# A change to a kernel

A Trainium2 kernel in raw Bass. Each change is traced through the code before it is run; then its result is given, and at the end why.

## The inputs

From the reference program:

~~~python
kernel_name = 'mk_pixart_resid_d1_seqx_r4_b2ca75'
~~~

The reference program's inputs, by name, type and shape:

~~~text
x: float32 [2, 1024, 256]
cond_1024: float32 [2, 256]
ctx_1024: float32 [2, 77, 256]
L0_xcond_attn1_wq: float32 [256, 1024]
L0_xcond_attn1_wk: float32 [256, 1024]
L0_xcond_attn1_wv: float32 [256, 1024]
L0_xcond_attn1_wo: float32 [1024, 256]
L0_xcond_attn1_bo: float32 [256]
L0_xcond_attn2_wq: float32 [256, 1024]
L0_xcond_attn2_wk: float32 [256, 1024]
L0_xcond_attn2_wv: float32 [256, 1024]
L0_xcond_attn2_wo: float32 [1024, 256]
L0_xcond_attn2_bo: float32 [256]
L0_xcond_ff_w1: float32 [256, 2048]
L0_xcond_ff_b1: float32 [2048]
L0_xcond_ff_w2: float32 [1024, 256]
L0_xcond_ff_b2: float32 [256]
L0_xcond_norm1_w: float32 [256, 512]
L0_xcond_norm1_b: float32 [512]
L0_xcond_norm2_w: float32 [256, 512]
L0_xcond_norm2_b: float32 [512]
L0_xcond_norm3_w: float32 [256, 512]
L0_xcond_norm3_b: float32 [512]
L0_ffn_w1: float32 [1024, 256]
L0_ffn_b1: float32 [1024]
L0_ffn_w2: float32 [256, 1024]
L0_ffn_b2: float32 [256]
~~~

## The kernel

This version passes the check below. Parts that the changes do not touch are left out, as marked.

~~~python
from collections import namedtuple
from contextlib import ExitStack
import concourse.bass as bass
from concourse import mybir
ALU = mybir.AluOpType
ACT = mybir.ActivationFunctionType
AX_X = mybir.AxisListType.X
F32 = mybir.dt.float32
F16 = mybir.dt.float16
BF16 = mybir.dt.bfloat16
P = 128
B, S, D = 2, 1024, 256
CTX = 77
H, DH = 16, 64
INNER = H * DH
F = 1024
KC = D // P
TPB = S // P
NT = B * TPB
NP = H // 2
FC = F // P
HALF = 512
TPH = HALF // P
VW = 2 * DH + 1
VP = VW + 1
WS = 64.0
RING = 4
SUM_AT = 5
CREDIT = 2
UNITS = B * NP
# ... lines 31 to 36 left out
FLOOR = 1e-5 * EPS ** 0.5
SCALE = DH ** -0.5
# ... lines 39 to 64 stand in the diff
SELF_RESTS = (14,)
CROSS_UNIT = (
# ... lines 67 to 75 left out
Step = namedtuple("Step", "kind ai g what c bank after no")
class Attention:
    def __init__(self, ai, name, keys):
        self.ai, self.name, self.keys = ai, name, keys
        self.ks = min(keys, P)
        self.kt = keys // self.ks
        self.kpc = min(self.kt, 2)
        self.groups = self.kt // self.kpc
        self.chunks = 4 * self.groups
        self.k_parts, self.v_tiles, self.max_parts = (2, 4, 2) if self.kt > 1 else (1, 1, 1)
        self.qk_items = 2 + self.k_parts
# ... lines 87 to 93 stand in the diff
        if g == 0 and self.kt > 1:
# ... lines 95 to 102 stand in the diff
        if self.kt > 1:
            return c not in SELF_RESTS if g < UNITS - 1 else bool(c % 2)
# ... lines 105 to 109 left out
class Schedule:
    def __init__(self, AT):
        self.AT, self.steps, self.last = AT, [], {}
        self.turn, self.outer, self.items = 0, 0, [0, 0]
        self.outer_banks = (2,)
    def bank(self, inner):
        if inner:
            self.turn += 1
            return (self.turn - 1) % 2
        self.outer += 1
        return self.outer_banks[self.outer % len(self.outer_banks)]
# ... lines 121 to 127 stand in the diff
        if bank is not None:
            self.last[bank] = step
        self.steps.append(step)
        return step
    def proj(self, ai, b, half, t, bank=None):
        return self.add("proj", ai, 8 * b + 4 * half + 3, (b, half, t), None, bank)
    def norm(self, kind, n, bank=None):
        return self.add(kind, 0, n, bank=bank)
    def extras(self, ai, g, c):
        tile = 2 * (g % 4)
        if ai == 0:
# ... lines 139 to 148 left out
            else:
                for t, slots in ((0, (4, 6, 8, 8, 9)), (1, (9, 11, 12, 12, 13))):
                    if c == slots[0]:
                        self.proj(0, 0, 1, tile + t)
                    for kind, slot in zip(("norm", "normT", "hi", "lo"), slots[1:]):
                        if c == slot:
                            self.norm(kind, NT + tile + t)
# ... lines 156 to 162 stand in the diff
        if g == 1 and c in (2, 4, 6, 8):
            self.add("split_low", what=c // 2 - 1, c=3)
        if (g, c) in ((14, 8), (14, 11), (15, 1)):
            self.add("split", c={8: 4, 11: 5, 1: 6}[c])
    def self_unit(self, a, g):
        stage = g // 4
# ... lines 169 to 180 stand in the diff
                    self.proj(0, g // 8 if kind == "projA" else 0, int(kind == "projB"), tile)
                elif stage == 0:
                    self.norm(kind if kind == "norm1" else kind[:-1], TPB + tile)
                else:
                    self.norm(kind, NT + tile)
    def cross_unit(self, a, g, first_max):
        for kind, *at in CROSS_UNIT:
# ... lines 188 to 191 left out
            elif kind == "proj":
                ai, b, half = (1, g // 8, 0) if g // 4 % 2 else (0, 1, 1) if g < 8 else (1, 0, 1)
# ... lines 194 to 197 left out
            elif kind in ("scores", "rest", "values"):
                v, c = g + at[0] // a.chunks, at[0] % a.chunks
                if 0 <= v < UNITS:
# ... lines 201 to 213 stand in the diff
            cut = 0 if c == a.chunks else (len(todo) + 1) // 2
            for v, what in todo[:cut]:
# ... lines 216 to 253 stand in the diff
        def first_item(kind, i, bank):
            self.add("item", 0, 0, (kind, i), bank=bank)
# ... lines 256 to 270 left out
        self.add("setup", what="tokens")
        self.add("setup", what="embed")
# ... lines 273 to 286 stand in the diff
                         7: [(1, ("q", 1))], 8: [(1, ("k", 0))], 9: [(0, n[0][0])], 10: [(0, n[0][1]), (0, n[1][0])],
# ... lines 288 to 296 stand in the diff
        for g in range(UNITS):
# ... lines 298 to 305 left out
    def program(self, engine):
        lags = SELF_LAGS.get(engine, {}), LAGS.get(engine, {})
        at = self.self_at, self.cross_at
# ... lines 309 to 331 left out
def build(nc, x, cond, ctx_in, w, out):
    AT = [Attention(0, "self", S), Attention(1, "cross", CTX)]
# ... lines 334 to 338 left out
    with es:
        def sb(name, shape, dt):
            return es.enter_context(nc.sbuf_tensor(name, shape, dt))
        def ps(name, shape, dt=F32):
            return es.enter_context(nc.psum_tensor(name, shape, dt))
# ... lines 344 to 349 left out
        HB = sb("head_operands", [P, 2, 2, 4, S], F16)
        ST = sb("qk_pairs", [P, 4, S], F16)
        VB = sb("values", [P, 2, TPB, 2, VP], F16)
        E = sb("exps", [P, RING, 1024], F32)
# ... lines 354 to 357 left out
        STk = sb("ctx_keys", [P, 2, 2, 80], F16)
        mx = sb("maxes", [P, 2, TPB, 2], F32)
        nm = sb("neg_max", [P, 2, TPB], F32)
        nmT = sb("neg_max_rows", [TPB, 2, P], F16)
        bias = sb("bias_rows", [P, 4, D], F32)
        ctxT = sb("ctxT", [P, 2, KC, B, 80], F16)
        identf = sb("identf", [P, P], F32)
# ... lines 365 to 368 left out
        fcol = sb("ff_b1_cols", [P, 16], F32)
        acol = sb("ff_b1_cols_ws", [P, FC], F32)
# ... lines 371 to 396 left out
        fbr = E[0:16, RING - 1, 0:P]
        nbr = stage[0:B, 0, 0:3 * 512].rearrange("b (i n) -> b i n", i=3)
        cst = stage[0:CTX, 1, 0:B * D].rearrange("s (b d) -> s b d", b=B)
# ... lines 400 to 409 left out
        stage4 = stage[:, :, :].rearrange("p a b -> p (a b)").rearrange("p (i n) -> p i n", i=RING)
        free_hb = HB[:, :, :, :, :].rearrange("p a b c d -> p (a b c d)")
# ... lines 412 to 422 stand in the diff
        w_loaded = [sem(f"w_loaded{i}") for i in range(4)]
        cond_loaded, norm1_loaded, small_loaded = sem("cond_loaded"), sem("norm1_loaded"), sem("small_loaded")
        stage_loaded = [sem(f"stage_loaded{i}") for i in range(2)]
        zeroed, cleared, warm = sem("zeroed"), sem("cleared"), sem("warm")
        consts = sem("consts")
        cond_T, cond_cols = sem("cond_T"), sem("cond_cols")
        emb_mm, emb_add, emb_rows, emb_T, cols_ready = (
            sem("emb_mm"), sem("emb_add"), sem("emb_rows"), sem("emb_T"), sem("cols_ready"))
        ctx_T, ctx_hi, ctx_ready = sem("ctx_T"), sem("ctx_hi"), sem("ctx_ready")
# ... lines 432 to 436 left out
        hT_T, hT_hi, hT_full, hT_done = sem("hT_T"), sem("hT_hi"), sem("hT_full"), sem("hT_done")
# ... lines 438 to 481 left out
        def hbuf(i, n=1):
            src = stage4 if i < NT - TPH else E
# ... lines 484 to 487 left out
        def consumed(st):
            if st.kind == "proj":
# ... lines 490 to 495 stand in the diff
            if kind == "v":
# ... lines 497 to 510 left out
        def queries(a, g, which):
            r = which + (0 if a.kt > 1 else 2 * (g % 2))
            return ST[:, r, :]
        def keys(a, g, which):
            return ST[:, 2 + which, :] if a.kt > 1 else STk[:, g % 2, which, :]
# ... lines 516 to 520 left out
        def _(sp):
# ... lines 522 to 534 left out
            for i in (1, 2):
                sp.dma_start(nw[:, i, :, :], w[f"norm{i + 1}_w"].rearrange("(k p) n -> p k n", p=P)).then_inc(small_loaded, 16)
                sp.dma_start(nbr[:, i, :], w[f"norm{i + 1}_b"].partition_broadcast(B)).then_inc(small_loaded, 16)
            sp.dma_start(cst, ctx_in.rearrange("b s d -> s b d")).then_inc(small_loaded, 16)
            sp.dma_start(fbr[:, :], w["ff_b1"].rearrange("(c p) -> c p", p=P)).then_inc(small_loaded, 16)
            for i, n in enumerate(("attn1_bo", "attn2_bo", "ff_b2", "ffn_b2")):
                sp.dma_start(bias[:, i, :], w[n].partition_broadcast(P)).then_inc(small_loaded, 16)
            load(raw[:, 3, :], "attn1_wo", FC, w_loaded[3])
            def restack(ai, g):
# ... lines 544 to 567 stand in the diff
                    load(stage[:, 0, :], "attn2_wv", KC, stage_loaded[0])
                elif n == 5:
                    load(stage[:, 1, :], "attn2_wo", FC, stage_loaded[1])
                elif n == 7:
                    for i in range(2):
                        sp.dma_start(stage[:, i, :], w["ff_w1"][i * P:(i + 1) * P, :]).then_inc(stage_loaded[i], 16)
# ... lines 574 to 579 left out
            for a in AT:
                for semaphore in a.sem.heads:
                    sp.sem_inc(semaphore, CREDIT)
# ... lines 583 to 588 stand in the diff
                    sp.wait_ge(ctx_T, 1)
                    sp.wait_ge(emb_rows, 4)
                    load(stage[:, 0, :], "attn2_wq", KC, stage_loaded[0])
                    load(stage[:, 1, :], "attn2_wk", KC, stage_loaded[1])
            s = AT[1].sem
            sp.wait_ge(s.scores, AT[1].chunks * (UNITS - 1))
            sp.wait_ge(s.rows[1], 16 * UNITS + CREDIT)
# ... lines 596 to 603 left out
            for f in finished:
                sp.wait_ge(f, 16 * (NT // 2))
        @block.tensor
        def _(pe):
            mm, tr = nc.tensor.matmul, nc.tensor.transpose
            pe.wait_ge(consts, 2)
            pe.wait_ge(cond_loaded, 16)
# ... lines 611 to 617 stand in the diff
                last.then_inc(emb_mm, 1)
            def columns(i, m):
                for c in range(4):
                    last = tr(m[:, i * 8 + c * 2:i * 8 + c * 2 + 2], emb[:, i, c * P:(c + 1) * P], identf[0:B, 0:B])
                return last
# ... lines 623 to 625 left out
            pe.wait_ge(emb_rows, 2)
            columns(0, M_[1]).then_inc(emb_T, 1)
            pe.wait_ge(cols_ready, 1)
# ... lines 629 to 645 stand in the diff
                for k in range(KC):
                    last = tr(ITEM[bank][:, k * P:(k + 1) * P], nrm[:, n % 2, k * P:(k + 1) * P], identf[:, :])
                last.then_inc(hT_T, 1)
            def project(ai, b, half, t, g, bank):
                s = AT[ai].sem
                if t % TPH < 2:
                    pe.wait_ge(s.o, CREDIT + 2 * g + t // TPH + 1)
# ... lines 653 to 661 left out
            def item(ai, g, what, m):
                a, s, kind = AT[ai], AT[ai].sem, what[0]
                b, hp, par = g // NP, g % NP, g % 2
# ... lines 665 to 681 left out
                elif kind == "v":
                    if g == 0:
                        pe.wait_ge(split_done, 7 if ai else 3)
                    for i in range(a.v_tiles):
                        for n_, (wh, xh) in enumerate(PASSES):
                            for c in range(KC):
                                o = b * S + (what[1] * a.v_tiles + i) * P
                                lhs = hT[:, xh, c, o:o + P] if ai == 0 else ctxT[:, xh, c, b, 0:CTX]
# ... lines 690 to 742 stand in the diff
                on_pool, count = a.rests(g, c)
                pe.wait_ge(s.rest_p if on_pool else s.rest_v, count)
                if ai == 1 and (g, c) == (0, 0):
                    pe.wait_ge(AT[0].sem.summed, CREDIT + 4 * UNITS)
                if gr == 0:
                    pe.wait_ge(s.summed, CREDIT + 4 * g + h * 2 + half - (a.kt == 1))
                if c == 0:
                    pe.wait_ge(s.v, a.v_items * (g + 1))
                slot = c % RING
                eb = E[0:a.ks, slot, :].bitcast(BF16).rearrange("p (n two) -> p n two", two=2)[:, :, 1]
                for q in range(TPH):
                    o = outs(a, c)[:, q * (DH + 1):(q + 1) * (DH + 1)]
                    for j in range(a.kpc):
                        kt = gr * a.kpc + j
# ... lines 757 to 763 left out
            def piece(st):
                if st.after:
                    pe.wait_ge(*consumed(st.after))
                if st.kind == "item":
                    item(st.ai, st.g, st.what, ITEM[st.bank])
                elif st.kind == "proj":
# ... lines 770 to 777 stand in the diff
                    setup(st.what)
# ... lines 779 to 781 left out
            pe.wait_ge(AT[1].sem.exps, CREDIT + AT[1].chunks * UNITS)
            pe.wait_ge(AT[1].sem.summed, CREDIT + 4 * UNITS)
# ... lines 784 to 963 left out
        def _(act):
            A = nc.scalar.activation
# ... lines 966 to 969 left out
            A(warmed[:, :], epsc[:, :], ACT.Copy).then_inc(warm, 1)
            def split_hi_part(n):
                dst, src, loaded, count = split_parts(n, 0)
                act.wait_ge(loaded, count)
                A(dst, src, ACT.Copy, scale=WS).then_inc(split_hi, 1)
# ... lines 975 to 981 stand in the diff
                A(raw[:, n, :], raw[:, n, :], ACT.Copy, scale=WS).then_inc(w_scaled, 1)
# ... lines 983 to 994 left out
            def item(ai, g, what, m, n_item):
                a, s, kind, par = AT[ai], AT[ai].sem, what[0], g % 2
# ... lines 997 to 999 left out
                if kind in ("q", "k"):
# ... lines 1001 to 1008 left out
                    A(dst[:, what[1] * HALF:what[1] * HALF + wid], m[:, 0:wid],
                      ACT.Copy, scale=1 / WS).then_inc(s.qk_hi, 1)
                elif kind == "v":
                    n = a.v_tiles
                    A(VB[0:a.ks, par, what[1] * n:(what[1] + 1) * n, :, DH:2 * DH],
                      m[0:a.ks, 0:n * P].rearrange("p (t h d) -> p t h d", h=2, d=DH),
# ... lines 1015 to 1025 stand in the diff
                    if batch and hp % 4 == 0:
                        act.wait_ge(proj_done, (2 * (batch - 1) + hp // 4 + 1) * TPB)
# ... lines 1028 to 1040 stand in the diff
                elif st.kind == "scores":
                    exps(st.ai, st.g, st.c)
# ... lines 1043 to 1244 left out
        def _(pool):
# ... lines 1246 to 1253 left out
            G.memset(identb[:, :], 0.0).then_inc(cleared, 1)
            pool.wait_ge(cleared, 2)
            for m in (identf, identb):
                G.affine_select(out=m[:, :], in_=m[:, :], compare_op=ALU.not_equal, fill=1.0, base=0,
                                pattern=[[-1, P]], channel_multiplier=1).then_inc(consts, 1)
            pool.wait_ge(consts, 2)
# ... lines 1260 to 1271 stand in the diff
            def rstd(n, par, ready):
                pool.wait_ge(ready, n + 1)
                G.tensor_tensor(ve[:, par:par + 1], mv[:, par, 1:2], epsc[:, :], ALU.add).then_inc(eps_done, 1)
                pool.wait_ge(eps_done, n + 1)
                G.tensor_tensor(rs[:, par:par + 1], ve[:, par:par + 1], mhalf[:, :], ALU.pow).then_inc(rstd_done, 1)
# ... lines 1277 to 1308 left out
            def setup(what):
# ... lines 1310 to 1319 left out
            pool.wait_ge(cleared, 10)
            for g in (0, 1):
                token_rstd(g)
# ... lines 1323 to 1329 stand in the diff
                                    ALU.subtract).then_inc(s.rest_p, 1)
# ... lines 1331 to 1455 left out
        def _(dve):
            V = nc.vector
            dve.wait_ge(consts, 2)
            def split(n):
                lo, src = split_parts(n, 1)[:2]
# ... lines 1461 to 1463 left out
            def statistics(n, src):
                par = n % 2
# ... lines 1466 to 1477 left out
            def normalise(n):
                par = n % 2
# ... lines 1480 to 1483 left out
            def token_stats(i):
# ... lines 1485 to 1489 left out
                    V.bn_stats(out=xst[:, t, :], in_=xr[:, i + t, :]).then_inc(x_stat, 1)
# ... lines 1491 to 1497 stand in the diff
                    V.tensor_tensor(emb[:, j, :], embedded[j], nbr[:, j, :], ALU.add).then_inc(emb_add, 1)
                dve.wait_ge(emb_add, i + n)
                V.tensor_scalar(emb[:, i:i + n, 0:D], emb[:, i:i + n, 0:D], 1.0, None, ALU.add).then_inc(emb_rows, 2)
            def columns(i, n, m):
                V.tensor_copy(ncol[:, i:i + n, :, :].rearrange("p i c b -> p (i c b)"), m[:, 8 * i:8 * (i + n)]).then_inc(cols_ready, 1)
            def setup(what):
# ... lines 1504 to 1510 left out
                elif what == "rows":
# ... lines 1512 to 1525 stand in the diff
            token_stats(0)
# ... lines 1527 to 1529 left out
            dve.wait_ge(emb_T, 1)
# ... lines 1531 to 1533 left out
            def h_full(n, m):
                par, norm, b = n % 2, n // NT, n % NT // TPB
# ... lines 1536 to 1541 left out
            def item(ai, g, what, m, n_item):
                a, s, kind, par = AT[ai], AT[ai].sem, what[0], g % 2
                if kind in ("q", "k"):
                    dve.wait_ge(s.qk_hi, a.qk_no(g, what) + 1)
                    wid = HALF if kind == "q" or ai == 0 else CTX
                    at = queries if kind == "q" else keys
                    sl = slice(what[1] * HALF, what[1] * HALF + wid)
                    V.scalar_tensor_tensor(out=at(a, g, 1)[:, sl], in0=m[:, 0:wid], scalar=1 / WS, in1=at(a, g, 0)[:, sl],
                                           op0=ALU.mult, op1=ALU.subtract).then_inc(s.qk, 1)
                elif kind == "v":
                    dve.wait_ge(s.v_hi, a.v_items * g + what[1] + 1)
                    n = a.v_tiles
                    src = m[0:a.ks, 0:n * P].rearrange("p (t d) -> p t d", d=DH)
                    vb = VB[0:a.ks, par, what[1] * n:(what[1] + 1) * n, :, :].rearrange("p t h c -> p (t h) c")
# ... lines 1556 to 1568 stand in the diff
                    if a.max_no(what) % a.max_items == a.max_items - 1:
                        if ai == 1 and g == 0:
                            dve.wait_ge(AT[0].sem.row, CREDIT + 2 * UNITS)
                        dve.wait_ge(s.row, CREDIT + 2 * g + h - 1)
                        dve.wait_ge(s.maxed, 2 * a.max_items * g + a.max_no(what) + 1)
                        V.tensor_reduce(nm[:, h, :], mx[:, h, :, 0:a.max_parts], AX_X, ALU.max,
                                        negate=True).then_inc(s.negmax, 1)
# ... lines 1576 to 1578 left out
                    V.tensor_tensor(ot[:, 1, :], m[:, :], ot[:, 0, :], ALU.subtract).then_inc(s.o, 1)
# ... lines 1580 to 1586 stand in the diff
                                    ALU.subtract).then_inc(s.rest_v, 1)
            def sums(ai, g, c):
                a, s = AT[ai], AT[ai].sem
                h, half, gr = a.chunk(c)
# ... lines 1591 to 1894 left out
~~~

## The check

Each version is built for the chip and then run in the instruction-level simulator with its race detector on. The run must end, and the outputs must be finite and agree with the reference within bounds. A version can fail by a data race, a semaphore race, a deadlock, NaN or inf, wrong values, a read of memory that it has not written, or a refusal by the build. The simulator fills memory that was never written with NaN and refuses most reads of bytes that still belong to an earlier tile. The race detector takes semaphore waits and drains, with what follows from them, as order. Queue order serves between TensorE's matmuls and transposes, except in the row-tile case below; on another engine it does not order a compute instruction's write after an earlier compute instruction's read, whatever the distance. It also counts as data races, when nothing orders them, two engines on one PSUM bank and 32-partition quadrant, reads included; two matmuls from different row tiles of one tiling mode into one bank and quadrant; and two Pool instructions in which different Q7 cores both read or both write the same 16 partitions, the cores being counted from each operand's start partition. A wait on an engine's compute instruction covers its earlier compute instructions. Most reads of SBUF or PSUM bytes last written under another tensor's name are refused, padding included.

## Change 1, to the kernel above

~~~diff
--- before.py
+++ after.py
@@ -39,26 +39,23 @@
 QS, QM, KH, KL = range(4)
 Q_HI, Q_LO, K_HI, K_LO = range(4)
 SELF_UNIT = (
-    ("max", 0, 1, 8), ("scores", 1), ("rest", 0), ("max", 0, 1, 9), ("q", 1, 0), ("max", 0, 1, 10), ("slot", 0),
-    ("rest", 1), ("scores", 2), ("values", 0), ("rest", 2), ("q", 1, 1), ("scores", 3), ("max", 0, 1, 11),
-    ("slot", 1), ("slot", 2), ("values", 1), ("k", 1, 0), ("scores", 4), ("scores", 5), ("k", 1, 1),
-    ("max", 0, 1, 12), ("rest", 3), ("max", 0, 1, 13), ("values", 2), ("rest", 4), ("rest", 5), ("scores", 6),
-    ("max", 0, 1, 14), ("norm1", 0), ("slot", 3), ("max", 0, 1, 15), ("projB", 0), ("rest", 6), ("values", 3),
-    ("row", 0, 1), ("rest", 7), ("v", 1, 0), ("slot", 4), ("scores", 7), ("slot", 5), ("values", 4),
-    ("normT1", 0), ("values", 5), ("max", 1, 0, 0), ("max", 1, 0, 1), ("values", 6), ("scores", 8),
-    ("max", 1, 0, 2), ("norm", 0), ("hi1", 0), ("slot", 6), ("max", 1, 0, 3), ("v", 1, 1), ("scores", 9),
-    ("rest", 8), ("max", 1, 0, 4), ("max", 1, 0, 5), ("values", 7), ("normT", 0), ("slot", 7), ("projA", 0),
-    ("max", 1, 0, 6), ("lo1", 0), ("slot", 8), ("rest", 9), ("norm1", 1), ("hi", 0), ("scores", 10),
-    ("max", 1, 0, 7), ("values", 8), ("rest", 10), ("lo", 0), ("max", 1, 0, 8), ("scores", 11),
-    ("max", 1, 0, 9), ("hi1", 1), ("max", 1, 0, 10), ("projB", 1), ("slot", 9), ("values", 9),
-    ("max", 1, 0, 11), ("normT1", 1), ("scores", 12), ("rest", 11), ("max", 1, 0, 12), ("max", 1, 0, 13),
-    ("slot", 10), ("projA", 1), ("lo1", 1), ("values", 10), ("norm", 1), ("max", 1, 0, 14), ("rest", 12),
-    ("values", 11), ("normT", 1), ("hi", 1), ("slot", 11), ("slot", 12), ("scores", 13), ("max", 1, 0, 15),
-    ("scores", 14), ("slot", 13), ("rest", 13), ("max", 1, 1, 0), ("row", 1, 0), ("values", 12),
-    ("max", 1, 1, 1), ("lo", 1), ("rest", 14), ("scores", 15), ("values", 13), ("rest", 15), ("max", 1, 1, 2),
-    ("max", 1, 1, 3), ("slot", 14), ("out", 0, 0), ("scores", 16), ("max", 1, 1, 4), ("values", 14),
-    ("max", 1, 1, 5), ("values", 15), ("max", 1, 1, 6), ("max", 1, 1, 7), ("slot", 15), ("out", 0, 1),
-    ("slot", 16))
+    ("max", 0, 6), ("scores", 2), ("scores", 3), ("rest", 0), ("q", 1, 0), ("slot", 0), ("rest", 1),
+    ("scores", 4), ("scores", 5), ("values", 0), ("max", 0, 7), ("rest", 2), ("q", 1, 1), ("scores", 6),
+    ("scores", 7), ("row", 0, 1), ("slot", 1), ("slot", 2), ("values", 1), ("k", 1, 0), ("scores", 8),
+    ("scores", 9), ("scores", 10), ("scores", 11), ("k", 1, 1), ("rest", 3), ("values", 2), ("rest", 4),
+    ("rest", 5), ("scores", 12), ("scores", 13), ("norm1", 0), ("slot", 3), ("projB", 0), ("rest", 6),
+    ("values", 3), ("rest", 7), ("v", 1, 0), ("slot", 4), ("scores", 14), ("scores", 15), ("slot", 5),
+    ("values", 4), ("normT1", 0), ("values", 5), ("max", 1, 0), ("values", 6), ("scores", 16), ("scores", 17),
+    ("norm", 0), ("hi1", 0), ("slot", 6), ("v", 1, 1), ("scores", 18), ("scores", 19), ("rest", 8),
+    ("max", 1, 1), ("values", 7), ("normT", 0), ("slot", 7), ("projA", 0), ("lo1", 0), ("slot", 8), ("rest", 9),
+    ("norm1", 1), ("hi", 0), ("scores", 20), ("scores", 21), ("values", 8), ("rest", 10), ("lo", 0),
+    ("max", 1, 2), ("scores", 22), ("scores", 23), ("hi1", 1), ("projB", 1), ("slot", 9), ("values", 9),
+    ("max", 1, 3), ("normT1", 1), ("scores", 24), ("scores", 25), ("rest", 11), ("slot", 10), ("projA", 1),
+    ("lo1", 1), ("values", 10), ("norm", 1), ("rest", 12), ("values", 11), ("normT", 1), ("hi", 1),
+    ("slot", 11), ("slot", 12), ("scores", 26), ("scores", 27), ("max", 1, 4), ("scores", 28), ("scores", 29),
+    ("slot", 13), ("rest", 13), ("row", 1, 0), ("values", 12), ("lo", 1), ("rest", 14), ("scores", 30),
+    ("scores", 31), ("values", 13), ("rest", 15), ("max", 1, 5), ("slot", 14), ("out", 0, 0), ("scores", 32),
+    ("scores", 33), ("values", 14), ("values", 15), ("slot", 15), ("out", 0, 1), ("slot", 16))
 SELF_LAGS = {"POOL": {"proj": 5, "norm1": 2, "lo": 1},
              "ACT": {"scores": -1, "row": 1, "hi": 2, "q": -2},
              "DVE": {"rest": -3, "v": -1, "k": 2}}
@@ -87,7 +84,8 @@
         self.restacked = ("k", self.k_parts - 1)
         self.restack_dmas = 3 if self.kt > 1 else 4
         self.v_items = self.kt // self.v_tiles
-        self.max_items = 2 * TPH * 2 if self.kt > 1 else 2
+        self.subs = self.kpc
+        self.max_items = TPH if self.kt > 1 else 2
     def qk_no(self, g, what):
         kind, i = what
         order = [("q", 0), ("q", 1), ("k", 0), ("k", 1)]
@@ -95,8 +93,7 @@
             order = [("q", 0), ("k", 0), ("q", 1), ("k", 1)]
         return self.qk_items * g + order.index(what)
     def max_no(self, what):
-        _, h, t, kh = what
-        return h * self.max_items + (t * 2 + kh if self.kt > 1 else t)
+        return what[1] if self.kt > 1 else what[1] * self.max_items + what[2]
     def chunk(self, c):
         return c // (2 * self.groups), (c // self.groups) % 2, c % self.groups
     def rest_on_pool(self, g, c):
@@ -121,7 +118,9 @@
     def add(self, kind, ai=0, g=0, what=None, c=None, bank=None):
         if kind == "item":
             self.items[ai] += 1
-            bank = bank or self.bank(what[0] in ("max", "row"))
+            if what[0] == "max" and ai == 0:
+                bank = 5
+            bank = bank or self.bank(ai == 1 and what[0] in ("max", "row"))
         elif kind in ("proj", "normT") and bank is None:
             bank = self.bank(kind == "normT" and len(self.outer_banks) > 1)
         step = Step(kind, ai, g, what, c, bank, self.last.get(bank), self.items[ai])
@@ -156,7 +155,7 @@
             self.notes(g, c)
             if late:
                 for v, what in self.boundary.get(c, ()):
-                    self.add("item", 1, v, what)
+                    self.add("item", 1, v, what, bank=3 if what[0] in ("max", "row") else None)
     def notes(self, g, c):
         if (g, c) in ((0, 2), (1, 2)):
             self.add("setup", what="tokens8" if g == 0 else "tokens12")
@@ -169,12 +168,12 @@
         pieces = {0: ("norm1", "normT1", "hi1", "lo1"), 2: ("projB", "norm", "normT", "hi", "lo")}.get(stage, ("projA",))
         for kind, *at in SELF_UNIT:
             if kind in ("scores", "rest", "values"):
-                self.add(kind, 0, g + at[0] // a.chunks, c=at[0] % a.chunks)
+                n = a.chunks * (a.subs if kind == "scores" else 1)
+                self.add(kind, 0, g + at[0] // n, c=at[0] % n)
             elif kind == "slot":
                 self.notes(g, at[0])
             elif kind in ("q", "k", "v", "row", "out", "max"):
-                what = (kind, at[1]) if kind != "max" else ("max", at[1], at[2] // 2, at[2] % 2)
-                self.add("item", 0, g + at[0], what)
+                self.add("item", 0, g + at[0], (kind, at[1]))
             elif kind in pieces:
                 tile = 2 * (g % 4) + at[0]
                 if kind[:4] == "proj":
@@ -201,13 +200,16 @@
                     self.add(kind, 1, v, c=c)
             elif 0 <= g + at[0] < UNITS:
                 self.add("item", 1, g + at[0], first_max[at[1]][at[2]] if kind == "max" else (kind, at[1]))
+    def scores(self, g, c):
+        for j in range(2):
+            self.add("scores", 0, g, c=2 * c + j)
     def unit(self, a, g, slots):
         ai = a.ai
         for c in range(a.chunks + 1):
             if c + 1 < a.chunks:
-                self.add("scores", ai, g, c=c + 1)
-            elif c + 1 == a.chunks and g + 1 < UNITS and a.kt > 1:
-                self.add("scores", ai, g + 1, c=0)
+                self.scores(g, c + 1)
+            elif c + 1 == a.chunks and g + 1 < UNITS:
+                self.scores(g + 1, 0)
             if c < a.chunks:
                 self.add("rest", ai, g, c=c)
             todo = [(g + du, what) for du, what in slots[c] if 0 <= g + du < UNITS]
@@ -216,38 +218,27 @@
                 self.add("item", ai, v, what)
             if c >= 1:
                 self.add("values", ai, g, c=c - 1)
-            for k, (v, what) in enumerate(todo[cut:]):
-                if c == a.chunks and a.kt == 1 and g + 1 < UNITS and k == len(todo) - cut - 1:
-                    self.add("scores", ai, g + 1, c=0)
+            for v, what in todo[cut:]:
                 self.add("item", ai, v, what)
-            if c == a.chunks and a.kt == 1 and g + 1 < UNITS and not todo:
-                self.add("scores", ai, g + 1, c=0)
             self.extras(ai, g, c)
     def attention(self):
         a, x = self.AT
-        m = [[("max", h, t, kh) for t in range(2 * TPH) for kh in range(2)] for h in range(2)]
         slots = [[] for _ in range(a.chunks + 1)]
         def put(table, slot, du, *items):
             table[slot] += [(du, i) for i in items]
-        k = 8
-        for i, n in enumerate((2, 1, 2, 1, 2)):
-            put(slots, i, 0, *m[1][k:k + n])
-            k += n
-        first = [[(0, i) for i in m[1][3 * c:3 * c + 3]] for c in range(5)] + [[(0, m[1][15])], [(0, ("row", 1))]]
-        first += [[] for _ in range(a.chunks - 6)]
-        put(slots, 5, 0, ("row", 1))
+        for i, t in ((0, 6), (1, 7)):
+            put(slots, i, 0, ("max", t))
+        put(slots, 2, 0, ("row", 1))
+        first = [[(0, ("max", 4)), (0, ("max", 5))], [(0, ("max", 6)), (0, ("max", 7))], [(0, ("row", 1))]]
+        first += [[] for _ in range(a.chunks - 2)]
         own = [len(s) for s in slots]
         for i, what in enumerate([("q", 0), ("q", 1), ("k", 0), ("k", 1)]):
             put(slots, i, 1, what)
-        k = 0
-        for i, n in ((6, 2), (7, 2), (8, 3), (9, 2), (10, 3), (11, 2), (12, 2)):
-            put(slots, i, 1, *m[0][k:k + n])
-            k += n
+        for i, t in ((7, 0), (9, 1), (10, 2), (12, 3), (14, 4), (16, 5)):
+            put(slots, i, 1, ("max", t))
         put(slots, 5, 1, ("v", 0))
         put(slots, 7, 1, ("v", 1))
-        put(slots, 13, 1, m[1][0], ("row", 0), m[1][1])
-        for i in (14, 15, 16):
-            put(slots, i, 1, *m[1][2 * (i - 13):2 * (i - 12)])
+        put(slots, 13, 1, ("row", 0))
         put(slots, 14, 0, ("out", 0))
         put(slots, 16, 0, ("out", 1))
         first = [f + s[n:] for f, s, n in zip(first, slots, own)]
@@ -273,14 +264,14 @@
         self.add("split", c=2)
         self.add("split_low", c=2)
         self.add("split", c=3)
-        for what in m[0]:
-            self.add("item", 0, 0, what)
+        for t in range(TPH):
+            self.add("item", 0, 0, ("max", t))
         self.add("setup", what="rows")
         self.add("item", 0, 0, ("row", 0))
         first_item("v", 0, 2)
         first_item("v", 1, 4)
-        self.add("setup", what="columns")
-        self.add("scores", 0, 0, c=0)
+        self.scores(0, 0)
+        self.add("setup", what="columns", bank=2)
         self.self_at = len(self.steps)
         n = [[("max", h, t, 0) for t in range(2)] for h in range(2)]
         self.boundary = {2: [(0, ("q", 0))], 3: [(0, ("q", 1))], 4: [(0, ("k", 0))], 6: [(1, ("q", 0))],
@@ -288,9 +279,13 @@
                          11: [(0, ("row", 0)), (0, n[1][1])], 12: [(0, ("row", 1)), (0, ("v", 0))]}
         for g in range(UNITS):
             if g in (0, UNITS - 1):
+                if g:
+                    self.last[3] = self.last[5]
                 self.unit(a, g, slots if g else first)
             else:
                 self.self_unit(a, g)
+        for j in range(2):
+            self.last[j] = Step("scores", 0, UNITS - 1, None, a.subs * (a.chunks - 1) + j, None, None, 0)
         self.add("scores", 1, 0, c=0)
         self.cross_at = len(self.steps)
         self.outer_banks = (2, 3)
@@ -412,11 +407,17 @@
         xs = free_hb[:, 0:2 * NT * D].bitcast(F32).rearrange("p (t d) -> p t d", t=NT)
         q2T = free_hb[:, 2 * NT * D + 2 * F:2 * NT * D + 4 * F].bitcast(BF16).rearrange("p (i f n) -> p i f n", i=2, f=FC)
         tern_w = free_hb[:, 2 * NT * D + 4 * F:2 * NT * D + 4 * F + 4096].bitcast(BF16).rearrange("p (i n) -> p i n", i=2)
-        SP_ = [ps(f"scores{i}", [P, 1024]) for i in range(2)]
+        SPQ = ps("scores", [P, 2048])
+        SP_ = [SPQ[:, i * 1024:(i + 1) * 1024] for i in range(2)]
         PV_ = [ps(f"outs{i}", [P, 512]) for i in range(2)]
         MM = ps("mixed", [P, 1024])
         M_ = [MM[:, i * 512:(i + 1) * 512] for i in range(2)]
-        ITEM = [M_[0], M_[1], PV_[1][:, :], SP_[1][:, HALF:2 * HALF], PV_[0][:, :]]
+        ITEM = [M_[0], M_[1], PV_[1][:, :], SP_[1][:, HALF:2 * HALF], PV_[0][:, :], SPQ[:, :]]
+        CTX_AT = 48
+        def main(h):
+            return slice(h * DH, (h + 1) * DH)
+        def other(h):
+            return slice((1 - h) * DH, (2 - h) * DH)
         def outs(a, c):
             return SP_[0][:, HALF:2 * HALF] if a.kt == 1 and c % 2 else PV_[0][:, :]
         x_loaded = [sem(f"x_loaded{i}") for i in range(4)]
@@ -490,6 +491,10 @@
                 return x_new, project_no(st.ai, *st.what) + 1
             if st.kind == "normT":
                 return hT_full, 2 * (st.g + 1)
+            if st.kind == "setup":
+                return ctx_ready, 2
+            if st.kind == "scores":
+                return AT[0].sem.exps, CREDIT + AT[0].chunks * AT[0].subs * st.g + st.c + 1
             a, s, kind, i = AT[st.ai], AT[st.ai].sem, st.what[0], st.what[1]
             if kind in ("q", "k"):
                 return s.qk, a.qk_no(st.g, st.what) + 1
@@ -544,24 +549,31 @@
                 a, s, par = AT[ai], AT[ai].sem, g % 2
                 sp.wait_ge(s.qk, a.qk_items * (g + 1))
                 if ai == 1 and g < 2:
-                    sp.wait_ge(AT[0].sem.scores, AT[0].chunks * (UNITS - 1 + g))
+                    sp.wait_ge(AT[0].sem.scores, AT[0].chunks * AT[0].subs * (UNITS - 1 + g))
                 if ai == 1 and g >= 2:
                     sp.wait_ge(s.scores, a.chunks * (g - 1))
                 for h in range(2):
                     if ai == 1:
                         sp.wait_ge(s.heads[h], 16 * a.restack_dmas * g + CREDIT)
-                    rows, n = slice(h * DH, (h + 1) * DH), a.keys
+                    rows, n = main(h), a.keys
                     hb = HB[:, par, h, :, :]
-                    moves = [(hb[0:DH, QS:QM + 1, :], queries(a, g, 0)[rows, :].unsqueeze(1).to_broadcast([DH, 2, S]))]
+                    moves = [(hb[rows, QS:QM + 1, :], queries(a, g, 0)[rows, :].unsqueeze(1).to_broadcast([DH, 2, S]))]
                     if ai == 0:
-                        moves += [(hb[0:DH, KH:KL + 1, :], ST[rows, K_HI:K_LO + 1, :]),
-                                  (hb[DH:P, QS:KH + 1:KH - QS, :], ST[rows, Q_LO:K_HI + 1, :])]
+                        moves += [(hb[rows, KH:KL + 1, :], ST[rows, K_HI:K_LO + 1, :]),
+                                  (hb[other(h), QS:KH + 1:KH - QS, :], ST[rows, Q_LO:K_HI + 1, :])]
                     else:
-                        moves += [(hb[0:DH, KH:KL + 1, 0:n], STk[rows, par, :, 0:n]),
-                                  (hb[DH:P, QS, :], queries(a, g, 1)[rows, :]),
-                                  (hb[DH:P, KH, 0:n], keys(a, g, 0)[rows, 0:n])]
+                        moves += [(hb[rows, KH:KL + 1, 0:n], STk[rows, par, :, 0:n]),
+                                  (hb[other(h), QS, :], queries(a, g, 1)[rows, :]),
+                                  (hb[other(h), KH, 0:n], keys(a, g, 0)[rows, 0:n])]
                     for dst, src in moves:
                         sp.dma_start(dst, src).then_inc(s.heads[h], 16)
+            def rows_out(g, half):
+                s = AT[0].sem
+                sp.wait_ge(s.row, CREDIT + 2 * g + half + 1)
+                for h in range(2):
+                    at = other(h).start
+                    sp.dma_start(HB[at:at + 1, g % 2, h, QM, half * HALF:(half + 1) * HALF].rearrange("a (t q) -> a t q", t=TPH),
+                                 nmT[TPH * h:TPH * h + TPH, half, :]).then_inc(s.rows[half], 16)
             def after_split(n):
                 sp.wait_ge(split_done, n + 1)
                 if n == 4:
@@ -583,6 +595,8 @@
             for st in STEPS:
                 if st.kind == "item" and st.what == AT[st.ai].restacked:
                     restack(st.ai, st.g)
+                elif st.kind == "item" and st.ai == 0 and st.what[0] == "row":
+                    rows_out(st.g, st.what[1])
                 elif st.kind == "split" and st.c > 3:
                     after_split(st.c)
                 elif st.kind == "setup" and st.what == "columns":
@@ -611,7 +625,7 @@
             for k in range(KC):
                 last = tr(M_[0][:, k * B:(k + 1) * B], condr[:, k * P:(k + 1) * P], identf[0:B, 0:B])
             last.then_inc(cond_T, 1)
-            embedded = (SP_[1][0:B, 0:512], SP_[0][0:B, 0:512], SP_[0][0:B, 512:1024])
+            embedded = (SP_[1][0:B, 0:512], M_[0][0:B, :], M_[1][0:B, :])
             def embed(i):
                 for k in range(KC):
                     last = mm(embedded[i], condT[:, k, :], nw[:, i, k, :], start=(k == 0), stop=(k == KC - 1))
@@ -629,17 +643,18 @@
             def setup(what):
                 if what == "embed":
                     pe.wait_ge(small_loaded, 16 * SMALL)
+                    pe.wait_ge(hT_full, 2 * TPB)
                     embed(1)
                     embed(2)
                 elif what == "columns":
                     pe.wait_ge(emb_rows, 4)
-                    columns(1, SP_[1])
-                    columns(2, SP_[1])
-                    tr(SP_[1][:, 32:48], fbr[:, :], identf[0:16, 0:16]).then_inc(emb_T, 1)
+                    columns(1, ITEM[2])
+                    columns(2, ITEM[2])
+                    tr(ITEM[2][:, 32:48], fbr[:, :], identf[0:16, 0:16]).then_inc(emb_T, 1)
                     for b in range(B):
                         for k in range(KC):
-                            o = HALF + (b * KC + k) * CTX
-                            last = tr(SP_[1][:, o:o + CTX], cst[:, b, k * P:(k + 1) * P], identf[0:CTX, 0:CTX])
+                            o = CTX_AT + (b * KC + k) * CTX
+                            last = tr(ITEM[2][:, o:o + CTX], cst[:, b, k * P:(k + 1) * P], identf[0:CTX, 0:CTX])
                     last.then_inc(ctx_T, 1)
             def norm_T(n, bank):
                 pe.wait_ge(nrm_done, n + 1)
@@ -690,53 +705,70 @@
                                 last = mm(m[0:a.ks, i * P:(i + 1) * P], lhs, W[:, 2, wh, wc[c]],
                                           start=(n_ == 0 and c == 0), stop=(n_ == 2 and c == KC - 1))
                 elif kind == "max":
-                    _, h, t, kh = what
-                    hb = HB[:, par, h, :, :]
-                    if (t, kh) == (0, 0):
-                        pe.wait_ge(s.heads[h], 16 * a.restack_dmas * (g + 1) + CREDIT)
-                        if (ai, g) == (0, 0):
-                            pe.wait_ge(cleared, 16)
                     if ai == 0:
-                        last = mm(m[:, :], hb[:, QS, t * P:(t + 1) * P], hb[:, KH, kh * HALF:(kh + 1) * HALF],
-                                  start=True, stop=True)
+                        t = what[1]
+                        if t == 0:
+                            for h in range(2):
+                                pe.wait_ge(s.heads[h], 16 * a.restack_dmas * (g + 1) + CREDIT)
+                            if g == 0:
+                                pe.wait_ge(cleared, 16)
+                        for kh in range(2):
+                            for h in range(2):
+                                hb = HB[main(h), par, h, :, :]
+                                o = h * S + kh * HALF
+                                last = mm(m[:, o:o + HALF], hb[:, QS, t * P:(t + 1) * P],
+                                          hb[:, KH, kh * HALF:(kh + 1) * HALF], start=True, stop=True)
                     else:
+                        _, h, t, _ = what
+                        hb = HB[:, par, h, :, :]
+                        if t == 0:
+                            pe.wait_ge(s.heads[h], 16 * a.restack_dmas * (g + 1) + CREDIT)
                         for i in range(TPH):
                             q = t * TPH + i
                             last = mm(m[:, i * CTX:(i + 1) * CTX], hb[:, QS, q * P:(q + 1) * P], hb[:, KH, 0:CTX],
                                       start=True, stop=True)
                 elif kind == "row":
-                    pe.wait_ge(s.negmax, CREDIT + 2 * g + what[1] + 1)
+                    if ai == 0:
+                        pe.wait_ge(s.maxed, 2 * a.max_items * g + TPH * (what[1] + 1))
+                    else:
+                        pe.wait_ge(s.negmax, CREDIT + 2 * g + what[1] + 1)
                     last = tr(m[0:TPB, 0:P], nm[:, what[1], :], identf[:, :])
                 else:
                     pe.wait_ge(s.summed, CREDIT + 4 * g + 3 + what[1])
                     for i in range(TPH):
                         last = tr(m[:, i * P:(i + 1) * P], Osb[:, what[1] * TPH + i, :], identf[:, :])
                 last.then_inc(s.item, 1)
-            def scores(ai, g, c):
-                a, s, par = AT[ai], AT[ai].sem, g % 2
+            def key_scores(ai, g, c, k0, o):
+                a, par = AT[ai], g % 2
+                h, half, gr = a.chunk(c)
+                hb = HB[:, par, h, :, half * HALF:(half + 1) * HALF]
+                kb = HB[:, par, h, :, k0:k0 + a.ks]
+                mm(o, kb[:, KH, :], hb[:, QS, :], start=True, stop=False)
+                mm(o, kb[:, KL, :], hb[:, QM, :], start=False, stop=True).then_inc(a.sem.scores, 1)
+            def self_scores(g, n):
+                a, s = AT[0], AT[0].sem
+                c, j = n // a.subs, n % a.subs
+                h, half, gr = a.chunk(c)
+                done = a.chunks * a.subs * g + n - 1
+                if done > 0:
+                    pe.wait_ge(s.exps, CREDIT + done)
+                else:
+                    pe.wait_ge(emb_rows, 4)
+                if (h, gr, j) == (0, 0, 0):
+                    pe.wait_ge(s.rows[half], 32 * (g + 1) + CREDIT)
+                key_scores(0, g, c, (gr * a.kpc + j) * P, M_[j])
+            def cross_scores(g, c):
+                a, s = AT[1], AT[1].sem
                 h, half, gr = a.chunk(c)
                 before = a.chunks * g + c - 1
-                if ai == 1 and before < 1:
-                    pe.wait_ge(AT[0].sem.exps, CREDIT + AT[0].chunks * UNITS + before)
-                elif before > 0:
+                if before < 1:
+                    pe.wait_ge(AT[0].sem.maxed, 2 * AT[0].max_items * UNITS)
+                else:
                     pe.wait_ge(s.exps, CREDIT + before)
-                elif before == 0:
-                    pe.wait_ge(cols_ready, 4)
-                    pe.wait_ge(ctx_ready, 2)
-                else:
-                    pe.wait_ge(emb_rows, 4)
-                if ai == 1 and c % 2 == 0:
+                if c % 2 == 0:
                     pe.wait_ge(s.summed, CREDIT + 4 * g + c - 2 if g or c else CREDIT)
-                if c % (2 * a.groups) == 0:
                     pe.wait_ge(s.rows[h], 16 * (g + 1) + CREDIT)
-                hb = HB[:, par, h, :, half * HALF:(half + 1) * HALF]
-                for j in range(a.kpc):
-                    k0 = (gr * a.kpc + j) * P
-                    kb = HB[:, par, h, :, k0:k0 + a.ks]
-                    o = SP_[c % 2][0:a.ks, j * HALF:(j + 1) * HALF]
-                    mm(o, kb[:, KH, :], hb[:, QS, :], start=True, stop=False)
-                    last = mm(o, kb[:, KL, :], hb[:, QM, :], start=False, stop=True)
-                last.then_inc(s.scores, 1)
+                key_scores(1, g, c, 0, SP_[c % 2][0:a.ks, 0:HALF])
             def values(ai, g, c):
                 a, s, par = AT[ai], AT[ai].sem, g % 2
                 h, half, gr = a.chunk(c)
@@ -770,8 +802,10 @@
                     project(st.ai, *st.what, st.g, st.bank)
                 elif st.kind == "normT":
                     norm_T(st.g, st.bank)
+                elif st.kind == "scores" and st.ai == 0:
+                    self_scores(st.g, st.c)
                 elif st.kind == "scores":
-                    scores(st.ai, st.g, st.c)
+                    cross_scores(st.g, st.c)
                 elif st.kind == "values":
                     values(st.ai, st.g, st.c)
                 elif st.kind == "setup":
@@ -975,7 +1009,7 @@
             def setup(what):
                 if what == "columns":
                     act.wait_ge(ctx_T, 1)
-                    A(ctxT[:, 0, :, :, 0:CTX], SP_[1][:, HALF:HALF + B * KC * CTX].rearrange("p (b k n) -> p k b n", b=B, k=KC),
+                    A(ctxT[:, 0, :, :, 0:CTX], ITEM[2][:, CTX_AT:CTX_AT + B * KC * CTX].rearrange("p (b k n) -> p k b n", b=B, k=KC),
                       ACT.Copy).then_inc(ctx_hi, 1)
             def scaled(n):
                 act.wait_ge(split_hi, n + 1)
@@ -1015,11 +1049,14 @@
                       ACT.Copy, scale=1 / WS).then_inc(s.v_hi, 1)
                 elif kind == "row":
                     if ai == 1 and g == 0:
-                        act.wait_ge(AT[0].sem.rows[what[1]], 16 * UNITS + CREDIT)
-                    act.wait_ge(s.rows[what[1]], 16 * g + CREDIT)
+                        act.wait_ge(AT[0].sem.rows[what[1]], 32 * UNITS + CREDIT)
+                    act.wait_ge(s.rows[what[1]], (16 if ai else 32) * g + CREDIT)
                     A(nmT[:, what[1], :], m[0:TPB, 0:P], ACT.Copy).then_inc(s.row, 1)
+                    if ai == 0:
+                        return
                     act.wait_ge(s.row, CREDIT + 2 * g + what[1] + 1)
-                    act.dma_start(HB[DH:DH + 1, par, what[1], QM, :].rearrange("a (t q) -> a t q", t=TPB),
+                    at = other(what[1]).start
+                    act.dma_start(HB[at:at + 1, par, what[1], QM, :].rearrange("a (t q) -> a t q", t=TPB),
                                   nmT[:, what[1], :]).then_inc(s.rows[what[1]], 16)
                 else:
                     batch, hp = 2 * ai + g // NP, g % NP
@@ -1028,13 +1065,14 @@
                     A(OT[:, hp, 0, what[1] * HALF:(what[1] + 1) * HALF], m[:, :], ACT.Copy).then_inc(s.o_hi, 1)
             def exps(ai, g, c):
                 a, s = AT[ai], AT[ai].sem
-                act.wait_ge(s.scores, a.chunks * g + c + 1)
+                act.wait_ge(s.scores, a.chunks * a.subs * g + c + 1)
                 if ai == 1 and g == 0:
                     act.wait_ge(AT[0].sem.exp_slots, AT[0].chunks * UNITS + c + 1)
-                else:
-                    act.wait_ge(s.exp_slots, a.chunks * g + c + 1)
-                n = a.kpc * HALF
-                A(E[0:a.ks, c % RING, 0:n], SP_[c % 2][0:a.ks, 0:n], ACT.Exp, scale=SCALE).then_inc(s.exps, 1)
+                elif c % a.subs == 0:
+                    act.wait_ge(s.exp_slots, a.chunks * g + c // a.subs + 1)
+                o = c % a.subs * HALF
+                src = SP_[c % 2][:, 0:HALF] if ai else M_[c % 2]
+                A(E[0:a.ks, c // a.subs % RING, o:o + HALF], src[0:a.ks, :], ACT.Exp, scale=SCALE).then_inc(s.exps, 1)
             def piece(st):
                 if st.kind == "item":
                     item(st.ai, st.g, st.what, ITEM[st.bank], st.no)
@@ -1260,12 +1298,13 @@
             for par in range(2):
                 for h in range(2):
                     for part in (QM, KL):
-                        G.memset(HB[DH:P, par, h, part, :].bitcast(F32), 0.0).then_inc(cleared, 1)
+                        G.memset(HB[other(h), par, h, part, :].bitcast(F32), 0.0).then_inc(cleared, 1)
             def ones_rows():
                 pool.wait_ge(cleared, 10)
                 for par in range(2):
                     for h in range(2):
-                        G.memset(HB[DH:DH + 1, par, h, KL, :], 1.0).then_inc(cleared, 1)
+                        at = other(h).start
+                        G.memset(HB[at:at + 1, par, h, KL, :], 1.0).then_inc(cleared, 1)
                 pool.wait_ge(cleared, 14)
                 for par in range(2):
                     G.memset(VB[:, par, :, :, 2 * DH:VW], 1.0).then_inc(cleared, 1)
@@ -1323,7 +1362,7 @@
             def rest(ai, g, c):
                 a, s = AT[ai], AT[ai].sem
                 if a.rest_on_pool(g, c):
-                    pool.wait_ge(s.exps, CREDIT + a.chunks * g + c + 1)
+                    pool.wait_ge(s.exps, CREDIT + a.subs * (a.chunks * g + c + 1))
                     e, n = E[0:a.ks, c % RING, 0:a.kpc * HALF], a.kpc * HALF
                     G.tensor_tensor(R[0:a.ks, c % RING, 0:n], e,
                                     e.bitcast(BF16).rearrange("p (n two) -> p n two", two=2)[:, :, 1],
@@ -1491,7 +1530,7 @@
                 dve.wait_ge(x_stat, i + n)
                 for t in range(n):
                     V.bn_aggr(out=xmv[:, i + t, :], in_=xst[:, t, :]).then_inc(x_var, 1)
-            embedded = (SP_[1][0:B, 0:512], SP_[0][0:B, 0:512], SP_[0][0:B, 512:1024])
+            embedded = (SP_[1][0:B, 0:512], M_[0][0:B, :], M_[1][0:B, :])
             def embedding(i, n):
                 dve.wait_ge(emb_mm, i + n)
                 for j in range(i, i + n):
@@ -1512,14 +1551,14 @@
                     embedding(1, 2)
                 elif what == "columns":
                     dve.wait_ge(emb_T, 2)
-                    columns(1, 2, SP_[1])
-                    V.tensor_copy(fcol[:, :], SP_[1][:, 32:48]).then_inc(cols_ready, 1)
-                    V.tensor_scalar(acol[:, :], SP_[1][:, 32:32 + FC], WS, None, ALU.mult).then_inc(cols_ready, 1)
+                    columns(1, 2, ITEM[2])
+                    V.tensor_copy(fcol[:, :], ITEM[2][:, 32:48]).then_inc(cols_ready, 1)
+                    V.tensor_scalar(acol[:, :], ITEM[2][:, 32:32 + FC], WS, None, ALU.mult).then_inc(cols_ready, 1)
                     dve.wait_ge(ctx_hi, 1)
                     for b in range(B):
-                        o = HALF + b * KC * CTX
+                        o = CTX_AT + b * KC * CTX
                         V.tensor_tensor(ctxT[:, 1, :, b, 0:CTX],
-                                        SP_[1][:, o:o + KC * CTX].rearrange("p (k n) -> p k n", k=KC),
+                                        ITEM[2][:, o:o + KC * CTX].rearrange("p (k n) -> p k n", k=KC),
                                         ctxT[:, 0, :, b, 0:CTX], ALU.subtract).then_inc(ctx_ready, 1)
             dve.wait_ge(cond_T, 1)
             V.tensor_copy(condT[:, :, :], M_[0][:, 0:KC * B].rearrange("p (k b) -> p k b", k=KC)).then_inc(cond_cols, 1)
@@ -1556,13 +1595,20 @@
                     V.scalar_tensor_tensor(out=vb[:, :, 0:DH], in0=src, scalar=1 / WS, in1=vb[:, :, DH:2 * DH],
                                            op0=ALU.mult, op1=ALU.subtract).then_inc(s.v, 1)
                 elif kind == "max":
-                    _, h, t, kh = what
-                    if (t, kh) == (0, 0):
+                    if ai == 0:
+                        half, t = what[1] // TPH, what[1] % TPH
+                        if t == 0:
+                            dve.wait_ge(s.row, CREDIT + 2 * g + half - 1)
+                        dve.wait_ge(s.item, n_item)
+                        V.tensor_reduce(nm[:, half, :].rearrange("p (h t) -> p h t", t=TPH)[:, :, t],
+                                        m.rearrange("p (h n) -> p h n", h=2), AX_X, ALU.max,
+                                        negate=True).then_inc(s.maxed, 1)
+                        return
+                    _, h, t, _ = what
+                    if t == 0:
                         dve.wait_ge(s.negmax, CREDIT + 2 * g + h - 1)
                     dve.wait_ge(s.item, n_item)
-                    if ai == 0:
-                        V.tensor_reduce(mx[:, h, t, kh:kh + 1], m[:, :], AX_X, ALU.max).then_inc(s.maxed, 1)
-                    else:
+                    if ai == 1:
                         V.tensor_reduce(mx[:, h, t * TPH:(t + 1) * TPH, 0],
                                         m[:, 0:TPH * CTX].rearrange("p (t n) -> p t n", n=CTX), AX_X,
                                         ALU.max).then_inc(s.maxed, 1)
@@ -1580,7 +1626,7 @@
             def rest(ai, g, c):
                 a, s = AT[ai], AT[ai].sem
                 if not a.rest_on_pool(g, c):
-                    dve.wait_ge(s.exps, CREDIT + a.chunks * g + c + 1)
+                    dve.wait_ge(s.exps, CREDIT + a.subs * (a.chunks * g + c + 1))
                     e, n = E[0:a.ks, c % RING, 0:a.kpc * HALF], a.kpc * HALF
                     V.tensor_tensor(R[0:a.ks, c % RING, 0:n], e,
                                     e.bitcast(BF16).rearrange("p (n two) -> p n two", two=2)[:, :, 1],
~~~

### Trace

**Step 1: the hunks in order.**
- SELF_UNIT: self score chunks become half-chunks (numbers 2 to 33), and eight two-head "max" items per unit replace thirty-two.
- Attention: `subs = kpc`, `max_items = TPH` for self, and a new `max_no`.
- `add`: a self max takes bank 5; a self row takes the outer bank.
- Boundary items: cross max and row go to bank 3.
- `self_unit`, `scores`, `unit`, `attention`: new step lists.
- Prologue: `self.scores(0, 0)` comes before `add("setup", what="columns", bank=2)`.
- Unit 15: `self.last[3] = self.last[5]`; after the loop, `last[0]` and `last[1]` become scores steps.
- PSUM: one `SPQ` of 2048 fp32 (banks 0 to 3), `ITEM[5]` = SPQ, and `CTX_AT = 48`.
- `consumed`: cases for setup (`ctx_ready`) and scores (`exps`).
- SP: restack puts head h on `main(h)`; `rows_out` raises `rows[half]` by 32 per unit.
- PE: embeds go to M_, "columns" to `ITEM[2]`, the max uses 64-row operands, and self and cross scores are separate functions.
- ACT: ctx copy from `ITEM[2]`, row, exps per half-chunk.
- Pool: memsets on `other(h)`; `rest` counts by subs.
- DVE: embedding from M_, "columns" from `ITEM[2]`, and a max reduced straight into nm.

**Step 2: PSUM space and operands.** SPQ takes 8 KiB per partition (4 banks), PV_ 2 banks and MM 2 banks, which is 8 in all, so it fits. The ctx region runs from 48 to 48 + 4·77 = 356, inside the 512 columns of `ITEM[2]`. Columns 8 to 24 and 32 to 48 stay below it, so nothing overlaps by address. The partition starts 0 and 64 in `main` and `other` are legal. No space problem appears.

**Step 3: row tiles in the new max.** `HB[main(h), ...]` has K = 64 at partition 0 or 64, so h selects a row tile. Could two row tiles meet in one bank? `o = h * S + kh * HALF` gives h=0 banks 0 and 1, and h=1 banks 2 and 3. Within an item they are disjoint. The next item has `after` = the previous bank-5 step, whose `maxed` count PE waits for, and each bank keeps its own row tile. The first embed, a full-height user of bank 2, precedes the heads wait through the q/k chain. Closed by the `o` expression.

**Step 4: self scores in M_.** For n=0, done = -1, so PE waits for `emb_rows` ≥ 4, which follows the DVE's reads of the embeddings in M_. For n=1, done = 0 and the wait is the same. For n=2 (M_[0]) it waits `exps ≥ CREDIT + 1`, so half-chunk 0 has been read. For g=15, n=31, done = 511 and bank M_[1] was last read by half-chunk 509, which is covered. ACT waits `scores ≥ 32g + c + 1`, matching one increment per `key_scores`. The E slot is `c // 2 % 4`, and `exp_slots` is awaited at the even half only. `rest` waits `exps ≥ CREDIT + 2·(16g + c + 1)`. The counts agree.

**Step 5: row path.** PE's row waits `maxed ≥ 8g + 4(half+1)`: four maxes for half 0 and eight for half 1, in issue order. DVE writes nm columns h·4 + t, and `rows_out` takes `nmT[4h:4h+4, half]` into query columns `half * HALF` onward. ACT reuses nmT only after `32 * g + CREDIT`, and the scores wait for `32 * (g + 1) + CREDIT`. The 16-to-32 change is made at every printed place.

**Step 6: boundary bank 3.** At unit 15, `last[3]` is the max t=5, yet max 6 and 7 follow at slots 0 and 1. Could a boundary max at slot 9 overwrite bank 3 while DVE reads t=7? The row 1 item at slot 2 makes PE wait `maxed ≥ 8·15 + 8`, on the same queue before slot 9. Closed there.

**Step 7: "columns" in `ITEM[2]`, PE side.** The code before wrote the columns to `SP_[1][:, 0:48]` and the ctx transposes to `SP_[1]` from `HALF`: two banks. Now PE issues:
`tr(ITEM[2][:, 32:48], fbr[:, :], identf[0:16, 0:16]).then_inc(emb_T, 1)`
and then, with no wait between, four
`last = tr(ITEM[2][:, o:o + CTX], ...)` at o = 48, 125, 202 and 279, followed by `last.then_inc(ctx_T, 1)`.
`ITEM[2]` is `PV_[1]`, a single 2 KiB bank, and these transposes write all 128 partitions.

**Step 8: DVE side.** `emb_T` is 1 after the first `columns(0, ...)` and 2 at the fbr transpose. DVE does
`dve.wait_ge(emb_T, 2)`, then `columns(1, 2, ITEM[2])`, whose `tensor_copy` reads `m[:, 8:24]`, then the fcol and acol reads of `ITEM[2][:, 32:48]`.
Is there anything that makes these three reads follow the ctx transposes? The only later wait is `dve.wait_ge(ctx_hi, 1)`, placed after all three. Does PE wait for DVE's `cols_ready` before the ctx transposes? The printed block has no such wait between the two. The `after` wait of the step covers only the earlier user of bank 2. So a PE write and a DVE read of one bank, in all four quadrants, are unordered.

The columns are disjoint, which does not help: the Trainium skill's PSUM page says two engines on the same bank and quadrant collide whatever the address, and asks for semaphores by bank and quadrant.

**Step 9: ACT side.** ACT waits `ctx_T ≥ 1` and reads `ITEM[2][:, CTX_AT:...]`. DVE's reads of columns 8 to 48 are not ordered against it either: DVE does not wait for `ctx_T`, and ACT does not wait for `cols_ready`. This is a second conflict, read against read, on the same bank. Only DVE's later ctx subtraction is safe, through `ctx_hi`.

**Step 10: later use of that bank.** The next bank-2 step waits `ctx_ready ≥ 2`, raised by DVE's last reads, which come after its column reads and after `ctx_hi`. That edge is sound but does not reach back into the setup.

**Step 11: could something stop the run earlier?** In the prologue, `self.scores(0, 0)` precedes "columns" and needs `emb_rows` = 4, raised by the "rows" setup, and `rows[0]` ≥ 32 + CREDIT, raised by `rows_out` after row 0. Neither depends on "columns", so no cycle is visible. The banks of the first q/k items and their order against the embeddings in M_ lie in lines left out; no fault is claimed there. Cross scores start after `maxed` = 128, so SPQ is free by then.

**Step 12: weighing.** The counts, aliases and row tiles hold where printed. The one fault is the packing of columns and ctx transposes into one bank while `emb_T` still releases DVE in the middle of PE's writes. The missing order is structural, so the detector should report it on every schedule, early in unit 0's setup. The forecast is a data race on the PSUM bank `PV_[1]`: PE's ctx transposes against DVE's column copy, with ACT against DVE behind it.

Verdict before the run: it fails with a data race (chance of passing: 4 in 100).

### Result

The version failed with a data race.

~~~text
PsumBankConflict: PSUM bank conflict (core 0): DVE READ(outs1) and the earlier PE WRITE(outs1) both use PSUM bank 5, partitions 0-31, and nothing orders them: the earlier instruction is PE instruction #134 and engine DVE is only synchronized with PE instructions through #130.
Prior Instruction I-715 :  PE Matmult out=[dt.float32@outs1_set+279:[[512, 128], [1, 77]]] in=[dt.float32@identf_set:[[128, 77], [1, 77]], dt.float32@stage_set+2432:[[4096, 77], [1, 128]]] start_tensor_calc=True stop_tensor_calc=True is_transpose=True tile_size=(128, 128) tile_position=(0, 0)  update:S[ctx_T]++1
Current Instruction I-19847 : DVE TensorCopy wait:S[emb_T]>=2 out=[dt.float32@norm_cols_set+8:[[24, 128], [1, 16]]] in=[dt.float32@outs1_set+8:[[512, 128], [1, 16]]]  update:S[cols_ready]++1
~~~

## Trying a fix

Steps 7 to 9 found this fault: DVE's `norm_cols` copy, released by `emb_T` at PE instruction #130, meets transpose #134 (`outs1`+279) in bank 5. DVE must follow both PE's last transpose and ACT's read; `ctx_hi`, awaited too late, supplies both orders.

~~~diff
--- before.py
+++ after.py
@@ -1552,8 +1552,8 @@
                 elif what == "columns":
                     dve.wait_ge(emb_T, 2)
+                    dve.wait_ge(ctx_hi, 1)
                     columns(1, 2, ITEM[2])
                     V.tensor_copy(fcol[:, :], ITEM[2][:, 32:48]).then_inc(cols_ready, 1)
                     V.tensor_scalar(acol[:, :], ITEM[2][:, 32:32 + FC], WS, None, ALU.mult).then_inc(cols_ready, 1)
-                    dve.wait_ge(ctx_hi, 1)
                     for b in range(B):
                         o = CTX_AT + b * KC * CTX
~~~

ACT raises `ctx_hi` after its own read, which waits for `ctx_T`, so DVE's first read of `ITEM[2]` now follows every PE write and ACT's read. No count changes. ACT's "columns" setup waits for nothing that DVE raises after this point, so no cycle is visible. The remaining risk is a second fault in the reordered units, which the run stopped too early to reach; the printed counts and bank waits hold there. Chance of passing: 75 in 100.

The patched version deadlocked.

~~~text
DeadlockException: Deadlock detected!
simulate(): machine quiescent with 23 timeline(s) still parked — deadlock:
  core 0 I-10796: parked on SemWait { wait: SyncWait { sync_type: semaphore, id: 216, ant_name: Some("self_row"), wait_mode: sem_ge_imm, wait_value: Some(34), wait_reg: None }, receive_overhead_ns: 12 }
  core 0 I-17324: parked on SemWait { wait: SyncWait { sync_type: semaphore, id: 219, ant_name: Some("cross_item"), wait_mode: sem_ge_imm, wait_value: Some(1), wait_reg: None }, receive_overhead_ns: 4 }
  core 0 I-19126: parked on SemWait { wait: SyncWait { sync_type: semaphore, id: 200, ant_name: Some("self_exps"), wait_mode: sem_ge_imm, wait_value: Some(494), wait_reg: None }, receive_overhead_ns: 35 }
  core 0 I-19128: parked on DeviceAcquire { device: Engine { engine: Pool, component: WAIT_STAGE }, role: OTHER, parts: DeviceParts { mask: 65535, mode: 0 } }
[cut]
~~~

### A second try, on top of the first

The first fault is gone; one that it hid now shows, in unit 15. `self_row` 34 is CREDIT + 2·15 + 1 + 1: row 1, at slot 2. Change 1 put that row in the outer bank, 2, the bank of the boundary's cross `("q", 0)` at the end of that slot; PE's `after` wait there therefore needs ACT's row. The lags `"row": 1` and `"q": -2` likely put ACT's q ahead of its row, and it waits for `cross_item` 1. Pool's 494 only follows. The message is cut. The q needs another bank: bank 3 is free, since PE's row waited for `maxed` 128. Moving all four boundary q items leaves the outer bank's parity alone. Boundary slot 11 has the same form: a max directly behind a row in bank 3.

~~~diff
--- before.py
+++ after.py
@@ -156,5 +156,5 @@
             if late:
                 for v, what in self.boundary.get(c, ()):
-                    self.add("item", 1, v, what, bank=3 if what[0] in ("max", "row") else None)
+                    self.add("item", 1, v, what, bank=3 if what[0] in ("max", "row", "q") else None)
     def notes(self, g, c):
         if (g, c) in ((0, 2), (1, 2)):
@@ -277,5 +277,5 @@
         self.boundary = {2: [(0, ("q", 0))], 3: [(0, ("q", 1))], 4: [(0, ("k", 0))], 6: [(1, ("q", 0))],
                          7: [(1, ("q", 1))], 8: [(1, ("k", 0))], 9: [(0, n[0][0])], 10: [(0, n[0][1]), (0, n[1][0])],
-                         11: [(0, ("row", 0)), (0, n[1][1])], 12: [(0, ("row", 1)), (0, ("v", 0))]}
+                         11: [(0, n[1][1]), (0, ("row", 0))], 12: [(0, ("row", 1)), (0, ("v", 0))]}
         for g in range(UNITS):
             if g in (0, UNITS - 1):
~~~

PE can issue the first cross q once its own row transpose is out, so ACT passes its q and reaches the row. Bank 3 stays ordered: the `maxed` wait precedes the q, and the boundary max waits for `qk`. With the max ahead of row 0 at slot 11, no max waits for ACT's row. No semaphore's total changes. The left-out lag code and cross phase remain the risk, as the run never reached the latter. Chance of passing: 70 in 100.

The patched version passed the check.

The patched version passes: both faults are cured in the simulator; it was not run on a chip. DVE's three column reads give up their overlap with ACT's copy. No run tested the slot 11 swap alone; the printed lines show no ACT wait on a max, so it may not have been needed. The lag reading guesses at left-out lines, and so does PE's `after` wait on the row, whose `consumed` case is not printed. The message's SemWait lines name no engine, and by the printed lines `rows_out` and DVE's unit-0 cross maxes wait for `self_row` 34 too. The first try's "bank waits hold there" was false: one deadlocked. So is "no max waits for ACT's row": DVE's last cross max per head waits on `row` counts.

## Why change 1 failed

The race turns on the check's rule that two engines on one bank and quadrant conflict, whatever the columns; the PSUM skill page says the same. Before the change the early `emb_T` was safe because the ctx transposes began at `HALF` of `SP_[1]`, in the next bank.

The deadlock, as the second try reads it, turns on another rule: a bank's `after` wait on PE must not need another engine's instruction that stands behind that engine's own wait for the same PE step or a later one; here the engine is ACT. Before the change `self.bank(what[0] in ("max", "row"))` gave a row an inner bank, 0 or 1, so the boundary's first cross q, in bank 2, had no wait on it.

On hardware the race can harm results: when the accesses overlap, the skill page gives `PSUM_COLLISION` and mostly wrong data for the colliding reader. No chip run of this version is shown.

The trace in hindsight. The forecast was right, and by the real cause. Steps 7 and 8 decided it: one bank, and `emb_T` at 2 before the ctx transposes. But step 12's "The one fault" is false: once the race was gone, unit 15 deadlocked. Step 11 looked for a cycle only in the prologue, and step 6 used the row at slot 2 without asking which step waits on its bank.

Step 4 is false in one number: "For g=15, n=31, done = 511". The code gives 16·2·15 + 31 − 1 = 510; half-chunk 509 is still covered. Step 11's "SPQ is free by then" is too wide: `maxed` at 128 covers the self maxes only, while the boundary's cross max and row steps use bank 3 of SPQ. The cross scores write banks 0 and 2, which that wait does free.

Step 3 rested on left-out lines: the `consumed` case for a max is not printed. Step 1's "embeds go to M_" holds only for embeds 1 and 2: `embedded[0]` stays in `SP_[1]`.

The second conflict of step 9, ACT against DVE, is real by the printed waits but unnamed in the message. The patched version does not have it, since DVE waits for `ctx_hi` first.

To carry over. When a change packs results that stood in two PSUM banks into one, check that every TensorE write to that bank is ordered before or after each read in the same quadrant, whatever the columns, and that accesses by two other engines are ordered too. When it moves a step to another bank, check the bank's new wait against the order in which each engine runs its steps.
